# A change to a kernel

A Trainium2 kernel in raw Bass. Each change is traced through the code before it is run; then its result is given, and at the end why.

## The inputs

The reference program's inputs, by name, type and shape:

~~~text
x: float32 [16, 256, 256]
ctx_1024: float32 [16, 256, 256]
mask_BxS2_bk0: bool [16, 256]
L0_attn_ln1_w: float32 [256]
L0_attn_ln1_b: float32 [256]
L0_attn_q_w: float32 [256, 256]
L0_attn_q_b: float32 [256]
L0_attn_k_w: float32 [256, 256]
L0_attn_k_b: float32 [256]
L0_attn_v_w: float32 [256, 256]
L0_attn_v_b: float32 [256]
L0_attn_o_w: float32 [256, 256]
L0_attn_o_b: float32 [256]
L0_attn_ln2_w: float32 [256]
L0_attn_ln2_b: float32 [256]
L0_attn_fc_w: float32 [1024, 256]
L0_attn_fc_b: float32 [1024]
L0_attn_proj_w: float32 [256, 1024]
L0_attn_proj_b: float32 [256]
L0_xattn_Wq: float32 [256, 256]
L0_xattn_bq: float32 [256]
L0_xattn_Wk: float32 [256, 256]
L0_xattn_bk: float32 [256]
L0_xattn_Wv: float32 [256, 256]
L0_xattn_bv: float32 [256]
L0_xattn_Wo: float32 [256, 256]
L0_xattn_bo: float32 [256]
L0_ffn_ew: float32 [6, 3]
L0_ffn_act_w: float32 [6]
L0_ffn_We: float32 [20, 256, 256]
L0_ffn_be: float32 [20, 256]
L0_ffn_Wq: float32 [6, 256, 256]
L0_ffn_Wk: float32 [6, 256, 256]
L0_ffn_Wv: float32 [6, 256, 256]
L0_ffn_Wo: float32 [6, 256, 256]
L0_ffn_ln_g: float32 [256]
L0_ffn_ln_b: float32 [256]
L1_attn_Wq: float32 [256, 256]
L1_attn_Wv: float32 [256, 256]
L1_attn_q_norm_w: float32 [16, 16]
L1_attn_v_norm_w: float32 [16, 16]
L1_xattn_Wq: float32 [256, 256]
L1_xattn_bq: float32 [256]
L1_xattn_Wkv: float32 [512, 256]
L1_xattn_bkv: float32 [512]
L1_xattn_qn_w: float32 [16]
L1_xattn_qn_b: float32 [16]
L1_xattn_kn_w: float32 [16]
L1_xattn_kn_b: float32 [16]
L1_xattn_Wo: float32 [256, 256]
L1_xattn_bo: float32 [256]
L1_ffn_w_freq_real: float32 [256, 256]
L1_ffn_w_freq_imag: float32 [256, 256]
L1_ffn_bias: float32 [256]
~~~

## The kernel

This version passes the check below. Parts that the changes do not touch are left out, as marked.

~~~python
from contextlib import ExitStack
import numpy as np
import concourse.bass as bass
from concourse import mybir
F32 = mybir.dt.float32
BF16 = mybir.dt.bfloat16
U8 = mybir.dt.uint8
ALU = mybir.AluOpType
ACT = mybir.ActivationFunctionType
AX = mybir.AxisListType.X
P = 128
NB = 16
S = 256
D = 256
NS = 4
NC = D // P
NH = 16
DH = D // NH
FH = 8
NODES = 6
MAX_PREV = 5
WINDOW = 64
SPAN = P + WINDOW
MASKED = -1e30
EXP_SET = "natural_log_exp_and_others"
GELU_SET = "gelu_and_others"
def cell_plan():
    plan, first = [], 0
    for c in range(NODES):
        n = min(c + 1, MAX_PREV)
        plan.append(((first + n - 1, first, first + n // 2), (c - 1, c - n, c - n + n // 2)))
        first += n
    return plan
CELL = cell_plan()
W_LOADED = (["a_q", "a_k", "a_v", "a_o"] + [f"fc{j}" for j in range(4)] + [f"proj{j}" for j in range(4)]
# ... lines 36 to 38 left out
STREAMED = W_LOADED[:18]
RING = 5
W_GROUPS = {"c": (18, 30), "y": (30, 34)}
W_COMPUTED = [f"{n}{c}" for c in range(NODES) for n in ("cq", "ck", "cv")] + ["fourier"]
WSLOT = {n: RING + i for i, n in enumerate(W_LOADED[18:] + W_COMPUTED)}
USED_BY = {("a_qkv", 0): ("a_q",), ("a_qkv", 1): ("a_k",), ("a_qkv", 2): ("a_v",), ("a_o", 0): ("a_o",),
# ... lines 45 to 47 left out
W_SETUP = ["wr", "wi", "cos", "sin", "nsin"] + [f"{n}{c}" for c in range(NODES)
                                                for n in ("eqT", "ekT", "evT", "wq", "wk", "wv")]
NODE_LOADS = ("eqT", "wq", "ekT", "wk", "evT", "wv")
COLS = (["ln1_w", "ln1_b", "ln2_w", "ln2_b"] + [f"fc_b{j}" for j in range(4)] + ["x_bq", "x_bk", "x_bv"]
        + [f"{n}{c}" for c in range(NODES) for n in ("bq", "bk", "bv")]
        + ["r_vw", "r_qw", "y_qw", "y_qb", "y_kw", "y_kb", "y_bv"])
CSLOT = {n: i for i, n in enumerate(COLS)}
ROWS = ["a_qb", "a_kb", "a_vb", "a_ob", "proj_b", "x_bo", "ln_g", "ln_b", "y_bq", "y_bk", "y_bo", "f_b", "n5_b"]
RSLOT = {n: i for i, n in enumerate(ROWS)}
SLOTS = 10
X, CT, XT = 0, 1, 2
RAW, AGAIN, Z = 6, 7, 7
A_QKV, ELU, MIX, BIG1, BIG2 = (3, 4, 5), (6, 7), 6, (7, 8), (9, 2)
X1, Z2, HIDDEN = 4, 5, 6
X_K, X_V, X_Q = (3, 5), (6, 7), 8
HOME = {-1: XT, 0: 1, 1: 5, 2: 7, 3: 5, 4: XT, 5: 9}
C_K, C_V, C_Q = 3, 6, 8
SQUARES, R_Q, R_QT, R_V, STATE, R_OUT = (4, 7), 8, (4, 7), (6, 3), 8, 9
Y_K, Y_K_SQ, Y_KT, MASKS = 5, 7, (4, 7), 8
Y_Q, Y_Q_SQ, Y_QT, Y_V = 9, 5, (1, 5), (6, 3)
CTX = 9
NMT = {"x": 4, "c": 4, "y": 8}
OUT = 7
PIECES = 16
PH = NC * NH // PIECES
PT0 = NS * SLOTS
SETUP0 = (NS - 1) * SLOTS
SSLOT = {f"{n}{c}": SETUP0 + 6 * (c % 3) + j for c in range(NODES) for j, n in enumerate(NODE_LOADS)}
SSLOT.update({n: SETUP0 + j for j, n in enumerate(W_SETUP[:5] + ["arT", "aiT"])})
BANKS, PAIRS, HALVES, LONG = 8, 4, 2, 2
SINGLE = range(4, BANKS)
def quad(n):
    if n < 4:
        return "x", None, n // 2, n % 2
    if n < 16:
        return "c", (n - 4) // 2, (n - 4) % 2, None
    return "y", None, (n - 16) // 2, n % 2
def setup_steps():
    steps = []
    def do(engine, op, a, us, *needs, takes=(), frees=()):
        steps.append((engine, op, a, us, needs, takes, frees))
        return engine, op, a
    def folded(op, a, us, engine, out_us, *needs, also=()):
        p = do("PE", op, a, us, *needs, takes=("misc",))
        return do(engine, op, a, out_us, p, *also, frees=((p, 0),))
    w, node, cb, last, scale = {}, {}, [], {}, []
    def fold(c):
        node[c] = do("SP", "node", c, 4.8, *last.get(c - 3, ()))
        for j, n in enumerate("qkv"):
            folded("fold", (n, c), 1.8, "ACT" if j % 2 else "DVE", 0.6, node[c])
        cb.append(folded("cb", c, 4.8, "DVE", 0.2, node[c]))
        last[c] = tuple(("PE", "fold", (n, c)) for n in "qkv") + (("PE", "cb", c),)
# ... lines 100 to 116 left out
def entry_steps():
    steps = []
    def do(engine, op, a, us, *needs, takes=(), frees=()):
        steps.append((engine, op, a, us, needs, takes, frees))
        return engine, op, a
    def through(op, a, us, engine, out_us, *needs, also=()):
        p = do("PE", op, a, us, *needs, takes=("misc",))
        return do(engine, op, a, out_us, p, *also, frees=((p, 0),))
    def layer_norm(n, ready, *also):
        st = do("DVE", "ln_st", n, 1.0, ready)
        r = do("ACT", "ln_r", n, 0.42, st)
        return do("DVE", "ln_n", n, 0.66 if n != 5 else 1.7, r, *also)
    load = do("SP", "load", 0, 2.6)
    kept = do("DVE", "kept", 0, 0.9, load)
# ... lines 131 to 165 left out
    x_v = through("x_v", 0, 1.75, "ACT", 0.56, clear)
    x_q = through("x_q", 0, 1.75, "ACT", 0.72, x_t)
    xb = do("POOL", "x+x_bo", 0, 1.25, x_t, ("DVE", "ob", 0))
    st_done, nm_done = {}, {}
    def heads(n, q, k, v):
        kind, c, f, par = quad(n)
        b = do("PE", "s", n, 0.88 if kind != "x" else 1.4, q, k, *((nm_done[n - 2],) if n >= 2 else ()),
               takes=("score", "score"))
        maxed = [do("DVE", "s", (n, p), 1.13 if kind != "x" else 0.87, b, frees=((b, p),)) for p in range(2)]
        maxed = [do("DVE", "split", n, 0.36, *maxed)]
        b = do("PE", "nm", n, 0.22, *maxed, *((st_done[n - 2],) if n >= 2 else ()), takes=("misc",))
        nm_done[n] = b
        nm = do("ACT", "nm", n, 0.28, b, frees=((b, 0),))
        s = st_done[n] = do("PE", "st", n, 1.12 if kind != "x" else 1.6, nm, *((st_done[n - 1],) if par == 1 else ()),
                            *(("PE", "fold", (k, c)) for k in "qkv" for c in (4, 5)), ("PE", "cb", 4), ("PE", "cb", 5),
                            takes=("score", "score" if par == 1 else "kept", "half") + (("open",) if par == 0 else ()))
        e = [do("ACT", "exp", (n, p), 0.91 if kind != "x" else 0.7, s, frees=((s, p),)) for p in range(2)]
        pv = do("PE", "pv", n, 1.75 if kind != "x" else 1.6, *e, v, *((("PE", "pv", n - 1),) if par == 1 else ()),
                frees=((s, 2),))
        if par == 0:
            return pv
        if par is None:
            opened = ((s, "rest"),)
        else:
            opened = (st_done[n - 1], "rest"), (st_done[n - 1], 3)
        r = do("ACT", "norm", n, 0.75, pv, kept)
        return do("DVE", "norm", n, 0.34, r, frees=opened)
    done = [heads(n, x_q, x_k, x_v) for n in range(4)]
    x_o = through("x_o", 0, 1.75, "DVE", 0.66, done[1], done[3], also=(xb,))
    x = layer_norm(4, x_o)
# ... lines 196 to 198 left out
    def keys(c):
        ck[c] = through("ck", c, 1.75, "ACT", 0.72, node[CELL[c][1][1]], ("ACT", "fold", ("k", c)),
                        ("DVE", "cb", c), *((st_done[2 * c + 2], st_done[2 * c + 3]) if c else ()))
    def values(c):
        cv[c] = through("cv", c, 1.75, "ACT", 0.5, node[CELL[c][1][2]], ("DVE", "fold", ("v", c)),
                        *((("PE", "pv", 2 * c + 2), ("PE", "pv", 2 * c + 3)) if c else ()))
# ... lines 205 to 233 left out
    sums = []
# ... lines 235 to 248 left out
        pv = do("PE", "rpv", f, 1.35, state, m0, m1, *((("PE", "rpv", f - 1),) if f else ()), frees=((p0, 0),))
# ... lines 250 to 257 left out
    y_q = do("DVE", "y_qs", 0, 0.6, y_q)
    y_q = do("ACT", "y_qs", 0, 0.5, y_q)
    y_q = do("DVE", "y_qn", 0, 0.65, y_q)
    y_v = through("y_v", 0, 1.75, "ACT", 0.6, out[1])
    y_q = through("y_q_t", 0, 0.44, "ACT", 1.8, y_q, ("PE", "y_v", 0))
    yb = do("POOL", "x+y_bo", 0, 1.25, y_t)
    done = [heads(n, y_q, y_k, y_v) for n in range(16, 20)]
# ... lines 265 to 272 left out
def program_plan():
    setup = setup_steps()
    steps = setup + entry_steps()
    place = {t[:3]: n for n, t in enumerate(steps)}
    after, left, freed_by = [[] for _ in steps], [0] * len(steps), [[] for _ in steps]
    for n, (_, _, _, _, needs, _, frees) in enumerate(steps):
# ... lines 279 to 282 left out
    tail = [0.0] * len(steps)
    for n in reversed(range(len(steps))):
        tail[n] = steps[n][3] + 0.1 + max([tail[m] for m in after[n]], default=0.0)
    rng = np.random.default_rng(400381)
    lean = [0.3 * v for v in rng.random(len(steps))]
    tail = [t * (1 + 0.0 * v) for t, v in zip(tail, rng.random(len(steps)))]
    first, last = place["SP", "load", 0], place["DVE", "ln_n", 9]
    missing = {(i, n): left[n] for i in range(-1, NB) for n in range(len(steps))}
    cleared = place["PE", "four", 2]
    bank, half, long_held = [True] * BANKS, [True] * HALVES, [0]
    def pick(takes):
        bank_left, half_left, units = list(bank), list(half), []
        for kind in takes:
# ... lines 296 to 333 left out
    def kept_mode(n):
        return steps[n][0] != "PE" or shift.get(steps[n][1], "full") == mode[0]
# ... lines 336 to 339 left out
    while events:
        now = min(events)[0]
        for event in sorted(ev for ev in events if ev[0] <= now):
            _, what, i, n = event
            events.remove(event)
            if what == 0:
                waiting[steps[n][0]].append((i, -tail[n], n))
            elif what == 1:
                idle[i] = True
            else:
                mark(i, n, True)
        for e in waiting:
            blocked = set()
            for i, t, n in sorted(waiting[e], key=lambda w: (
                    ((2.5 if e == "SP" else 1.5) if w[0] < 0 else w[0]) + (0 if kept_mode(w[2]) else 0.8) + lean[w[2]], w[1], w[2])):
                if not idle[e]:
                    break
                _, op, a, us, _, takes, _ = steps[n]
# ... lines 358 to 395 left out
PLAN, STREAM = program_plan()
class Dry:
    def _self(self, *a, **k):
        return self
    matmul = transpose = activation = copy = preload_act_table_set = tensor_tensor = tensor_scalar = _self
    scalar_tensor_tensor = tensor_reduce = reciprocal = tensor_copy = bn_stats = bn_aggr = memset = _self
    affine_select = dma_start = wait_ge = then_inc = drain = _self
class Signal:
    def __init__(self, sem, step=1):
        self.sem, self.step, self.n = sem, step, 0
def build(nc, x, ctx_in, mask, w_all, w_setup, cols, rows, ew, act_w, out):
    ctx = ExitStack()
    with ctx:
        def sb(name, shape, dt=F32):
            return ctx.enter_context(nc.sbuf_tensor(name, shape, dt))
        def signal(name, step=1):
            return Signal(ctx.enter_context(nc.semaphore(name)), step)
        W = sb("weights", [P, RING + len(WSLOT), NC, D])
# ... lines 414 to 424 left out
        em = sb("em", [P, 2])
        m16 = sb("m16", [P, 2])
        eps = sb("eps", [P, 3])
        ones = sb("ones", [P, P])
        ones_bf = sb("ones_bf", [P, P], BF16)
        one_of = sb("one_of", [P, 2, 32])
        ewb = sb("ewb", [P, 3 * NODES])
        ews = sb("ews", [P, NODES, 3])
        actb = sb("actb", [P, NODES])
# ... lines 434 to 444 left out
        pair = [ctx.enter_context(nc.psum_tensor(f"banks{u}", [P, 2, 512], F32)) for u in range(PAIRS)]
# ... lines 446 to 463 left out
        vec = [signal(f"s_vector{s}") for s in range(NS)]
# ... lines 465 to 472 left out
        counted, home, half_of, before, streamed_to = {}, {}, {}, {}, {}
        def tell(sig, *key):
            sig.n += sig.step
            counted[key] = (sig.sem, sig.n)
            return sig.sem, sig.step
        def when(*key):
            return counted.get(key, (None, 1))
        def at(*key):
            return unit[home.get(key, 0)]
        def freed(*key):
            return evicted[home.get(key, 0)].sem, 1
        def wslot(name):
            return W[:, WSLOT[name] if name in WSLOT else streamed_to.get(name, 0), :, :]
        def wflat(name):
            return W[:, WSLOT[name], :, :].rearrange("p c n -> p (c n)")
        def sslot(name):
            return work[:, SSLOT[name], :].rearrange("p (c n) -> p c n", c=NC)
        def c_(name, c):
            return col[:, c, CSLOT[name]:CSLOT[name] + 1]
        def cpair(name):
            return col[:, :, CSLOT[name]]
        def r1(name):
            return row[:, RSLOT[name], :]
        def r_(name):
            return row[:, RSLOT[name], :].unsqueeze(1).broadcast_to([P, NC, D])
        def slot(s, i):
            return work[:, s * SLOTS + i, :].rearrange("p (c n) -> p c n", c=NC)
        def flat(s, i, n=1):
            return work[:, s * SLOTS + i:s * SLOTS + i + n, :].rearrange("p a n -> p (a n)")
        def by_head(s, i):
            return slot(s, i).rearrange("p c (h d) -> p (c h) d", d=DH)
        def parity(t, par):
            return t.rearrange("p c (j w d) -> p (c j) w d", w=2, d=DH)[:, :, par, :]
        def hstat(s, j):
            return small[s]["head"][:, j].rearrange("p c h -> p (c h)")
        def halves(t):
            return t[:, :].rearrange("p (c n) -> p c n", c=NC)
        def of_entry(dram, i):
            return dram[i].rearrange("(c p) n -> p c n", p=P)
        def pt(half, g, n=1):
            return work[:, PT0 + 4 * half + g:PT0 + 4 * half + g + n, :]
        def nmax(s, n, part=0):
            return small[s]["nmx"][:, n % 2].rearrange("p c (g r) -> p g c r", r=32)[:, :, :, part]
        def upper(t):
            return t.bitcast(BF16).rearrange("p (n h) -> p n h", h=2)[:, :, 1]
        def nmax_upper(s, n, part):
            return small[s]["nmx"].bitcast(BF16)[:, n % 2].rearrange("p c (g r h) -> p g c r h", r=32, h=2)[:, :, :, part, 1]
        def stored_nmax(s, n):
            return slot(s, NMT[quad(n)[0]])[:, n % 2, :]
        def queries(kind, kc):
            return slice(kc * WINDOW, kc * WINDOW + SPAN) if kind == "x" else slice(0, S)
        def operands(s, n):
            kind, c, f, par = quad(n)
            if kind == "x":
                return slot(s, X_Q), slot(s, X_K[par]), slot(s, X_V[par])
            if kind == "c":
                return slot(s, C_Q), slot(s, C_K), slot(s, C_V)
            return slot(s, Y_QT[par]), slot(s, Y_KT[par]), slot(s, Y_V[par])
        def ctx_out(s, n):
            kind, c, f, par = quad(n)
            return slot(s, CTX)[:, f, :]
        def mix_views(s, p):
            c, h = p // (PIECES // NC), (p % (PIECES // NC)) * PH
            q = slot(s, A_QKV[0])[:, c, :].rearrange("p (h d) -> p h d", d=DH)[:, h:h + PH, :]
            k = slot(s, A_QKV[1])[:, c, :].rearrange("p (h d) -> p h d", d=DH)
            v = slot(s, A_QKV[2])[:, c, :].rearrange("p (h d) -> p d h", d=DH)
            mix = slot(s, MIX)[:, c, :].rearrange("p (h g) -> p h g", g=NH)[:, h:h + PH, :]
            big1 = flat(s, BIG1[p % 2]).rearrange("p (h g d) -> p h g d", g=NH, d=DH)
            big2 = flat(s, BIG2[p % 2]).rearrange("p (h g d) -> p h g d", g=NH, d=DH)
            return q, k, v, mix, big1, big2
        LN = {1: (X, Z, 0), 2: (X1, Z2, 0), 3: (X, X, 0), 4: (X, X, 0), 5: (HOME[5], HOME[5], 1),
              6: (X, X, 0), 7: (X, X, 0), 8: (X, X, 0), 9: (X, OUT, 0)}
        LN_READY = {1: ("x",), 2: ("a_o",), 3: ("down",), 4: ("x_o",), 5: ("node", 5), 6: ("ln_n", 5),
                    7: ("r_o",), 8: ("y_o",), 9: ("f",)}
        FOURIER = (("arT", (("wr", "cos"), ("wi", "sin")), 1.0), ("aiT", (("wi", "cos"), ("wr", "nsin")), 1.0),
                   ("fourier", (("arT", "cos"), ("aiT", "nsin")), 1.0 / D))
        def tensor(e):
# ... lines 550 to 552 left out
            def once(*key):
                if key not in met:
                    met.add(key)
                    e.wait_ge(*when(*key))
            def arrived(*names):
                for w in names:
                    e.wait_ge(*when("streamed", w, i))
                    streamed_to[w] = STREAM[w, i][0]
            uses, holder, halves_used, picked = [0] * len(unit), [None] * BANKS, [None] * HALVES, []
            def take(kind, *key):
                u = picked.pop(0) + (0 if kind == "score" else PAIRS)
                banks = (2 * u, 2 * u + 1) if kind == "score" else (u - PAIRS,)
                for b in banks:
                    if holder[b] and (b % 2 == 0 or kind != "score" or holder[b] != holder[b - 1]):
                        e.wait_ge(evicted[holder[b][0]].sem, holder[b][1])
                uses[u] += 1
                for b in banks:
                    holder[b] = (u, uses[u])
                counted[key], home[key] = (evicted[u].sem, uses[u]), u
                return unit[u]
            def book(i, n):
                half = picked.pop(0)
                half_of[i, n], before[i, n] = half, halves_used[half]
                halves_used[half] = (i, n)
            def transposes(b, src):
                for f in range(NC):
                    for c in range(NC):
                        ins = e.transpose(b[:, f * 256 + c * P:f * 256 + c * P + P],
                                          src[:, c, f * P:f * P + P], ident[:, :])
                return ins
            def tokens(b, w, xin, start=True, stop=True, closed=True):
                for m in range(NC):
                    for k in range(NC):
                        ins = e.matmul(b[:, m * 256:m * 256 + 256], xin[:, k, m * P:m * P + P],
                                       wslot(w)[:, k, :], start=(k == 0 and (m == 0 or closed)) if start else False,
                                       stop=(k == NC - 1 and (m == NC - 1 or closed)) if stop else False)
                return ins
            def features(b, w, xin, start=True, stop=True, closed=True):
                for m in range(NC):
                    for k in range(NC):
                        ins = e.matmul(b[:, m * 256:m * 256 + 256], wslot(w)[:, k, m * P:m * P + P],
                                       xin[:, k, :], start=(k == 0 and (m == 0 or closed)) if start else False,
                                       stop=(k == NC - 1 and (m == NC - 1 or closed)) if stop else False)
                return ins
            def banded(b, count):
                for j in range(count):
                    e.matmul(b[j // 2][:, j % 2, :].rearrange("p (c n) -> p c n", c=NC)[:, :, 0:SPAN], ident_bf[:, :],
                             band[:, :, :], start=True, stop=False)
            def product(b, pairs):
                for m in range(NC):
                    k = 0
                    for left, right in pairs:
                        for kc in range(NC):
                            ins = e.matmul(b[:, m * 256:m * 256 + 256], sslot(left)[:, kc, m * P:m * P + P],
                                           sslot(right)[:, kc, :], start=(k == 0), stop=(k == NC * len(pairs) - 1))
                            k += 1
                return ins
            for i, op, a, units in PLAN["PE"]:
# ... lines 611 to 753 left out
                elif op == "st":
# ... lines 755 to 761 left out
                    for kc in range(NC):
# ... lines 763 to 768 left out
                        for g in range(4):
# ... lines 770 to 772 left out
                            if kc == NC - 1 and g == 1:
                                ins.then_inc(*tell(pe[s], "st mm", a, 0, i))
                    ins.then_inc(*tell(pe[s], "st mm", a, 1, i))
                elif op == "pv":
                    kind, c, f, par = quad(a)
                    q, k, v = operands(s, a)
                    e.wait_ge(*when("exp", a, 0, i))
                    e.wait_ge(*when("exp", a, 1, i))
                    if kind == "c":
                        e.wait_ge(*when("cv", c, i))
                    elif par == 0:
                        e.wait_ge(*when(f"{kind}_v", i))
                    first, last = par in (0, None), par in (1, None)
                    if first:
                        picked[:] = [2 * home["exp", a, 1, i]]
                        take("ctx", "norm", a + (kind != "c"), i)
                    b = at("norm", a if last else a + 1, i)
                    half = half_of[i, a]
                    for what in range(2):
                        for kc in range(NC):
                            for g in range(4):
                                left = (v[:, kc, 128 * f + 32 * g:128 * f + 32 * g + 32] if what == 0
                                        else one_of[:, par, :] if par is not None else ones[:, 0:32])
                                right = pt(half, g)[:, 0, :]
                                qq = queries(kind, kc)
                                cut = SPAN if kind == "x" and kc and first else qq.stop
                                for lo, hi in ((qq.start, cut), (cut, qq.stop))[:1 + (cut < qq.stop)]:
                                    ins = e.matmul(b[32 * g:32 * g + 32, what * 256 + lo:what * 256 + hi], left,
                                                   right[:, kc * 256 + lo - qq.start:kc * 256 + hi - qq.start],
                                                   start=(first and what == 0 and kc == 0),
                                                   stop=(last and what == 1 and kc == NC - 1),
                                                   tile_position=(0, 32 * g))
                    ins.then_inc(*tell(pe[s], "pv mm", a, i))
                elif op == "x_o":
                    e.wait_ge(*when("norm", 1, i))
                    e.wait_ge(*when("norm", 3, i))
                    arrived("x_o")
                    tokens(take("misc", "x_o", i), "x_o", slot(s, CTX)).then_inc(*tell(pe[s], "x_o mm", i))
                elif op == "c_t":
# ... lines 812 to 910 left out
                elif op == "y_q":
                    e.wait_ge(*when("y_t", i))
                    once("centred", "y_q", NH)
                    tokens(take("misc", "y_q raw", i), "y_q", slot(s, XT)).then_inc(*tell(pe[s], "y_q mm", i))
                elif op == "y_q_t":
                    e.wait_ge(*when("y_q", i))
                    transposes(take("misc", "y_q_t", i), slot(s, Y_Q)).then_inc(*tell(pe[s], "y_q_t mm", i))
                elif op == "y_v":
                    e.wait_ge(*when("rout", 1, i))
                    tokens(take("misc", "y_v", i), "y_v", slot(s, CT)).then_inc(*tell(pe[s], "y_v mm", i))
                elif op == "y_o":
                    e.wait_ge(*when("norm", 17, i))
                    e.wait_ge(*when("norm", 19, i))
                    tokens(take("misc", "y_o", i), "y_o", slot(s, CTX)).then_inc(*tell(pe[s], "y_o mm", i))
                elif op == "f_t":
                    e.wait_ge(*when("ln_n", 8, i))
                    transposes(take("misc", "f_t", i), slot(s, X)).then_inc(*tell(pe[s], "f_t mm", i))
                elif op == "f":
                    e.wait_ge(*when("f_t", i))
                    once("four", 2)
                    tokens(take("misc", "f", i), "fourier", slot(s, XT)).then_inc(*tell(pe[s], "f mm", i))
        def vector(e):
            e.wait_ge(*when("selected"))
            e.tensor_reduce(mine[:, :], blocks[:, :, :], AX, ALU.add).then_inc(*tell(setup_vec, "mine"))
            e.tensor_reduce(m16[:, :], mark[:, :, :], AX, ALU.add).then_inc(*tell(setup_vec, "m16"))
            e.wait_ge(*when("mine"))
            e.tensor_reduce(em[:, :], mine[:, :].rearrange("p (a b) -> p b a", b=2), AX, ALU.add).then_inc(
                *tell(setup_vec, "em"))
            e.wait_ge(*when("m16"))
            e.tensor_scalar(m16big[:, :], m16[:, :], -MASKED, None, ALU.mult)
            e.wait_ge(*when("em"))
            e.wait_ge(*when("vectors"))
            e.tensor_copy(ews[:, :, :].rearrange("p c i -> p (c i)"), ewb[:, :]).then_inc(*tell(setup_vec, "ews"))
            e.wait_ge(*when("ews"))
            e.tensor_scalar(ews[:, :, 0], ews[:, :, 0], float(1.0 / np.sqrt(D // FH)), None, ALU.mult).then_inc(
                *tell(setup_vec, "scales"))
            e.tensor_copy(one_of[:, :, :].rearrange("p w (a d) -> p w a d", d=DH)[:, 0, 0, :], ones[:, 0:DH])
            e.tensor_copy(one_of[:, :, :].rearrange("p w (a d) -> p w a d", d=DH)[:, 1, 1, :], ones[:, 0:DH])
            for par in range(2):
                e.tensor_scalar(xbk[:, par, :], cpair("x_bk"), em[:, par:par + 1], None, ALU.mult)
                e.tensor_scalar(rqw[:, par, :], cpair("r_qw"), em[:, par:par + 1], None, ALU.mult)
# ... lines 952 to 954 left out
                e.tensor_scalar(yqb[:, par:par + 1], c_("y_qb", 0), em[:, par:par + 1], 0.25, ALU.mult, ALU.mult)
            e.tensor_scalar(xbq[:, :], cpair("x_bq"), 0.25, None, ALU.mult).then_inc(*tell(setup_vec, "masked"))
            e.wait_ge(*when("masked"))
            e.tensor_tensor(yqb[:, :], yqb[:, :], m16[:, :], ALU.add)
# ... lines 959 to 961 left out
            def once(*key):
                if key not in met:
                    met.add(key)
                    e.wait_ge(*when(*key))
            for i, op, a, _ in PLAN["DVE"]:
# ... lines 967 to 998 left out
                        e.tensor_reduce(ws, t, AX, ALU.add).then_inc(*tell(setup_vec, "sums", a, n))
# ... lines 1000 to 1011 left out
                    e.tensor_reduce(t["kept"][:, 0:1], t["mrow8"][:, :], AX, ALU.max).then_inc(*tell(vec[s], "kept", i))
# ... lines 1013 to 1015 left out
                    e.tensor_scalar(t["kept"][:, 2:3], t["kept"][:, 0:1], t["kept"][:, 1:2], -1.0, ALU.mult, ALU.mult
                                    ).then_inc(*tell(vec[s], "minus kept", i))
# ... lines 1018 to 1087 left out
                elif op == "s":
# ... lines 1089 to 1091 left out
                    if n >= 2 and p == 0:
                        e.wait_ge(*when("nm mm", n - 2, i))
                    w = SPAN if kind == "x" else S
                    b = at("max", n, p, i)[:, :, :].rearrange("p j (c n) -> p j c n", c=NC)[:, :, :, 0:w]
# ... lines 1096 to 1105 left out
                elif op == "norm":
                    e.wait_ge(*when("inverse sums", a, i))
                    kind, c, f, par = quad(a)
                    e.tensor_tensor(ctx_out(s, a), at("norm", a, i)[:, 0:S], ctx_out(s, a), ALU.mult).then_inc(
                        *freed("norm", a, i))
                elif op == "co" and a == NODES - 1:
                    e.wait_ge(*when("node mm", a, i))
                    once("n5")
                    e.tensor_tensor(slot(s, HOME[a]), halves(at("node", a, i)), r_("n5_b"), ALU.add).then_inc(
# ... lines 1115 to 1119 left out
                elif op == "r_sc":
# ... lines 1121 to 1126 left out
                    else:
                        scale = hstat(s, a).rearrange("p (j w) -> p j w", w=2)
                        e.wait_ge(*when("cleared again", i))
                        for par in range(2):
                            ins = e.tensor_tensor(parity(slot(s, R_V[par]), par), parity(src, par),
# ... lines 1132 to 1181 left out
        def scalar(e):
            table = [None]
            def use(name):
                if table[0] != name:
                    e.preload_act_table_set(name)
                    table[0] = name
# ... lines 1188 to 1191 left out
            def once(*key):
                if key not in met:
                    met.add(key)
                    e.wait_ge(*when(*key))
            def affine(src, dst, w, bias):
                for c in range(NC):
                    ins = e.activation(dst[:, c, :], halves(src)[:, c, :], ACT.Identity,
                                       scale=w(c) if w else 1.0, bias=bias(c) if bias else 0.0)
                return ins
            def rstd(s, var, lnv, out_, e_, scale, *key):
                use(EXP_SET)
                e.activation(lnv, var, ACT.Ln, bias=eps[:, e_:e_ + 1], scale=scale).then_inc(
                    *tell(act[s], "log variance", *key))
                e.wait_ge(*when("log variance", *key))
                return e.activation(out_, lnv, ACT.Exp, scale=-0.5)
            for i, op, a, _ in PLAN["ACT"]:
# ... lines 1208 to 1264 left out
                    ins.then_inc(*freed("x_k", i))
                elif op in ("x_v", "y_v"):
                    e.wait_ge(*when(f"{op} mm", i))
                    e.wait_ge(*(when("cleared", i) if op == "x_v" else when("rpv mm", 1, i)))
                    for par in range(2):
                        ins = e.activation(parity(slot(s, (X_V if op == "x_v" else Y_V)[par]), par), parity(halves(at(op, i)), par),
                                           ACT.Copy)
# ... lines 1272 to 1276 left out
                elif op == "nm":
                    e.wait_ge(*when("nm mm", a, i))
                    if a >= 2:
                        e.wait_ge(*when("st mm", a - 2, 1, i))
                    e.activation(stored_nmax(s, a), at("nm", a, i)[:, 0:S], ACT.Copy).then_inc(*freed("nm", a, i))
                elif op == "exp":
                    n, p = a
                    kind, c, f, par = quad(n)
                    use(EXP_SET)
                    e.wait_ge(*when("st mm", n, p, i))
                    if p == 0 and before.get((i, n)):
                        ii, nn = before[i, n]
                        e.wait_ge(*(when("pv mm", nn, ii) if not isinstance(nn, str) else when("rpv mm", int(nn[1]), ii)))
                    for c in (4, 5):
                        for k in "qkv":
# ... lines 1292 to 1295 left out
                    dst = pt(half_of.get((i, n), 0), 2 * p, 2).rearrange("p j (c n) -> p j c n", c=NC)[:, :, :, 0:w]
                    e.activation(dst, src, ACT.Exp).then_inc(*freed("exp", n, p, i))
                elif op == "norm":
                    kind, c, f, par = quad(a)
                    use(EXP_SET)
                    e.wait_ge(*when("pv mm", a, i))
                    e.activation(ctx_out(s, a), at("norm", a, i)[:, S:2 * S], ACT.Ln).then_inc(
                        *tell(act[s], "log sums", a, i))
                    e.wait_ge(*when("log sums", a, i))
                    if kind == "y":
                        e.wait_ge(*when("minus kept", i))
                    e.activation(ctx_out(s, a), ctx_out(s, a), ACT.Exp,
                                 scale=t["kept"][:, 2:3] if kind == "y" else -1.0).then_inc(
                        *tell(act[s], "inverse sums", a, i))
                elif op in ("cq", "ck"):
                    e.wait_ge(*when(f"{op} mm", a, i))
                    once("cb", a)
                    if op == "ck" and a:
                        e.wait_ge(*when("st mm", 2 * a + 2, 1, i))
                        e.wait_ge(*when("st mm", 2 * a + 3, 1, i))
                    dst = slot(s, C_Q if op == "cq" else C_K)
                    affine(at(op, a, i), dst, None, lambda c: cb[:, "qk".index(op[1]), a, c:c + 1]).then_inc(
                        *freed(op, a, i))
                elif op == "cv":
                    e.wait_ge(*when("cv mm", a, i))
                    if a:
                        e.wait_ge(*when("pv mm", 2 * a + 2, i))
                        e.wait_ge(*when("pv mm", 2 * a + 3, i))
                    e.activation(flat(s, C_V), at("cv", a, i)[:, :], ACT.Copy).then_inc(*freed("cv", a, i))
                elif op == "co" and a < NODES - 1:
                    e.wait_ge(*when("node mm", a, i))
# ... lines 1327 to 1361 left out
                elif op == "y_q_t":
                    e.wait_ge(*when("y_q_t mm", i))
                    e.wait_ge(*when("y_v mm", i))
                    for par in range(2):
                        ins = affine(at("y_q_t", i), slot(s, Y_QT[par]), lambda c: yqw[:, par:par + 1],
                                     lambda c: yqb[:, par:par + 1])
                    ins.then_inc(*freed("y_q_t", i))
        def gpsimd(e):
# ... lines 1370 to 1373 left out
            e.memset(same_head[:, :], 1.0)
            e.memset(ones[:, :], 1.0)
            e.memset(ones_bf[:, :], 1.0)
            e.memset(one_of[:, :, :], 0.0)
            e.memset(mark[:, :, :], 0.0)
            e.memset(blocks[:, :, :], 1.0)
            for s in range(NS):
                e.memset(small[s]["nmx"][:, :, :, :], 0.0)
            e.memset(eps[:, 0:1], 1e-5)
            e.memset(eps[:, 1:2], 1e-6)
            e.memset(eps[:, 2:3], 1e-8).then_inc(*tell(setup_pool, "filled"))
            e.wait_ge(*when("filled"))
            for m in (ident, ident_bf):
                e.affine_select(out=m[:, :], in_=m[:, :], compare_op=ALU.not_equal, fill=1.0, base=0,
# ... lines 1388 to 1411 left out
            def once(*key):
                if key not in met:
                    met.add(key)
                    e.wait_ge(*when(*key))
            for i, op, a, _ in PLAN["POOL"]:
# ... lines 1417 to 1450 left out
                elif op == "x+x1":
# ... lines 1452 to 1454 left out
                    e.wait_ge(*when("x+proj_b", i))
                    e.tensor_tensor(flat(s, X), flat(s, X), flat(s, X1), ALU.add).then_inc(
                        *tell(pool[s], "x+x1", i))
                elif op == "clear":
                    e.wait_ge(*when("down mm", 1, i))
                    e.memset(flat(s, X_V[0]), 0.0)
                    e.memset(flat(s, X_V[1]), 0.0).then_inc(*tell(pool[s], "cleared", i))
                elif op == "clear2":
                    e.wait_ge(*when("pv mm", 14, i))
                    e.wait_ge(*when("pv mm", 15, i))
                    e.memset(flat(s, R_V[0]), 0.0)
                    e.memset(flat(s, R_V[1]), 0.0).then_inc(*tell(pool[s], "cleared again", i))
                elif op in ("x+x_bo", "x+ln_b", "x+y_bo", "x+f_b"):
                    e.wait_ge(*{"x+x_bo": when("x_t mm", i), "x+ln_b": when("node mm", -1, i),
                                "x+y_bo": when("y_t mm", i), "x+f_b": when("f_t mm", i)}[op])
                    if op == "x+x_bo":
                        once("ob")
                    e.tensor_tensor(slot(s, X), slot(s, X), r_(op[2:]), ALU.add).then_inc(*tell(pool[s], op, i))
        def sync(e):
            def operand(name, sig, *key):
                e.dma_start(sslot(name), w_setup[W_SETUP.index(name)].rearrange("(c p) n -> p c n", p=P)).then_inc(
                    *tell(sig, *key))
            def used_by(w, i):
                if w == "x_o" and i < 0:
                    return ("ob mm",)
                if w in ("a_q", "a_k", "a_v"):
                    return "a_qkv mm", ("a_q", "a_k", "a_v").index(w), i
                if w in ("r_q", "r_v"):
                    return "r_qv mm", ("r_q", "r_v").index(w), i
                if w[:2] == "fc":
                    return "fc mm", int(w[2]), i
                if w[:4] == "proj":
                    return "down mm", int(w[4]) // 2, i
                return f"{w} mm", i
# ... lines 1489 to 1551 left out
def kernel(**inputs):
# ... lines 1553 to 1562 left out
    col = {"ln1_w": a["L0_attn_ln1_w"], "ln1_b": a["L0_attn_ln1_b"], "ln2_w": a["L0_attn_ln2_w"],
           "ln2_b": a["L0_attn_ln2_b"], "x_bq": a["L0_xattn_bq"], "x_bk": a["L0_xattn_bk"], "x_bv": a["L0_xattn_bv"],
           "r_vw": a["L1_attn_v_norm_w"].reshape(D), "r_qw": a["L1_attn_q_norm_w"].reshape(D), "y_qw": np.tile(a["L1_xattn_qn_w"], NH),
           "y_qb": np.tile(a["L1_xattn_qn_b"], NH), "y_kw": np.tile(a["L1_xattn_kn_w"], NH),
           "y_kb": np.tile(a["L1_xattn_kn_b"], NH), "y_bv": bkv[D:]}
# ... lines 1568 to 1590 left out
    for name, v in arrays.items():
        v = np.ascontiguousarray(v)
        given[f"in_{name}"] = v
        args.append(nc.dram_tensor(f"in_{name}", v.shape, mybir.dt.from_np(v.dtype), kind="ExternalInput").ap())
    args.append(nc.dram_tensor("out_0", (NB, S, D), F32, kind="ExternalOutput").ap())
# ... lines 1596 to 1599 left out
~~~

## The check

Each version is built for the chip and then run in the instruction-level simulator with its race detector on. The run must end, and the outputs must be finite and agree with the reference within bounds. A version can fail by a data race, a semaphore race, a deadlock, NaN or inf, wrong values, a read of memory that it has not written, or a refusal by the build. The simulator fills memory that was never written with NaN and refuses most reads of bytes that still belong to an earlier tile. The race detector takes semaphore waits and drains, with what follows from them, as order. Queue order serves between TensorE's matmuls and transposes, except in the row-tile case below; on another engine it does not order a compute instruction's write after an earlier compute instruction's read, whatever the distance. It also counts as data races, when nothing orders them, two engines on one PSUM bank and 32-partition quadrant, reads included; two matmuls from different row tiles of one tiling mode into one bank and quadrant; and two Pool instructions in which different Q7 cores both read or both write the same 16 partitions, the cores being counted from each operand's start partition. A wait on an engine's compute instruction covers its earlier compute instructions. Most reads of SBUF or PSUM bytes last written under another tensor's name are refused, padding included.

## Change 1, to the kernel above

~~~diff
--- before.py
+++ after.py
@@ -74,6 +74,7 @@
 SETUP0 = (NS - 1) * SLOTS
 SSLOT = {f"{n}{c}": SETUP0 + 6 * (c % 3) + j for c in range(NODES) for j, n in enumerate(NODE_LOADS)}
 SSLOT.update({n: SETUP0 + j for j, n in enumerate(W_SETUP[:5] + ["arT", "aiT"])})
+SWAP = [(lane + DH) % 32 for lane in range(32)]
 BANKS, PAIRS, HALVES, LONG = 8, 4, 2, 2
 SINGLE = range(4, BANKS)
 def quad(n):
@@ -166,7 +167,7 @@
     x_v = through("x_v", 0, 1.75, "ACT", 0.56, clear)
     x_q = through("x_q", 0, 1.75, "ACT", 0.72, x_t)
     xb = do("POOL", "x+x_bo", 0, 1.25, x_t, ("DVE", "ob", 0))
-    st_done, nm_done = {}, {}
+    st_done, nm_done, part = {}, {}, {}
     def heads(n, q, k, v):
         kind, c, f, par = quad(n)
         b = do("PE", "s", n, 0.88 if kind != "x" else 1.4, q, k, *((nm_done[n - 2],) if n >= 2 else ()),
@@ -180,14 +181,18 @@
                             *(("PE", "fold", (k, c)) for k in "qkv" for c in (4, 5)), ("PE", "cb", 4), ("PE", "cb", 5),
                             takes=("score", "score" if par == 1 else "kept", "half") + (("open",) if par == 0 else ()))
         e = [do("ACT", "exp", (n, p), 0.91 if kind != "x" else 0.7, s, frees=((s, p),)) for p in range(2)]
-        pv = do("PE", "pv", n, 1.75 if kind != "x" else 1.6, *e, v, *((("PE", "pv", n - 1),) if par == 1 else ()),
+        pv = do("PE", "pv", n, 1.75 if kind == "c" else 0.9, *e, v, *((("PE", "pv", n - 1),) if par == 1 else ()),
                 frees=((s, 2),))
         if par == 0:
+            part[n] = do("ACT", "part", n, 0.7, pv)
             return pv
         if par is None:
             opened = ((s, "rest"),)
         else:
             opened = (st_done[n - 1], "rest"), (st_done[n - 1], 3)
+            sums = do("DVE", "sums", n, 1.35, pv, part[n - 1], frees=opened)
+            r = do("ACT", "norm", n, 0.75, sums, kept)
+            return do("DVE", "norm", n, 0.34, r)
         r = do("ACT", "norm", n, 0.75, pv, kept)
         return do("DVE", "norm", n, 0.34, r, frees=opened)
     done = [heads(n, x_q, x_k, x_v) for n in range(4)]
@@ -258,7 +263,8 @@
     y_q = do("DVE", "y_qs", 0, 0.6, y_q)
     y_q = do("ACT", "y_qs", 0, 0.5, y_q)
     y_q = do("DVE", "y_qn", 0, 0.65, y_q)
-    y_v = through("y_v", 0, 1.75, "ACT", 0.6, out[1])
+    filled = do("POOL", "fill", 0, 1.1, ("PE", "rpv", 1))
+    y_v = through("y_v", 0, 1.75, "ACT", 0.6, out[1], also=(filled,))
     y_q = through("y_q_t", 0, 0.44, "ACT", 1.8, y_q, ("PE", "y_v", 0))
     yb = do("POOL", "x+y_bo", 0, 1.25, y_t)
     done = [heads(n, y_q, y_k, y_v) for n in range(16, 20)]
@@ -283,9 +289,6 @@
     tail = [0.0] * len(steps)
     for n in reversed(range(len(steps))):
         tail[n] = steps[n][3] + 0.1 + max([tail[m] for m in after[n]], default=0.0)
-    rng = np.random.default_rng(400381)
-    lean = [0.3 * v for v in rng.random(len(steps))]
-    tail = [t * (1 + 0.0 * v) for t, v in zip(tail, rng.random(len(steps)))]
     first, last = place["SP", "load", 0], place["DVE", "ln_n", 9]
     missing = {(i, n): left[n] for i in range(-1, NB) for n in range(len(steps))}
     cleared = place["PE", "four", 2]
@@ -351,7 +354,7 @@
         for e in waiting:
             blocked = set()
             for i, t, n in sorted(waiting[e], key=lambda w: (
-                    ((2.5 if e == "SP" else 1.5) if w[0] < 0 else w[0]) + (0 if kept_mode(w[2]) else 0.8) + lean[w[2]], w[1], w[2])):
+                    ((2.5 if e == "SP" else 1.5) if w[0] < 0 else w[0]) + (0 if kept_mode(w[2]) else 0.5), w[1], w[2])):
                 if not idle[e]:
                     break
                 _, op, a, us, _, takes, _ = steps[n]
@@ -399,7 +402,7 @@
         return self
     matmul = transpose = activation = copy = preload_act_table_set = tensor_tensor = tensor_scalar = _self
     scalar_tensor_tensor = tensor_reduce = reciprocal = tensor_copy = bn_stats = bn_aggr = memset = _self
-    affine_select = dma_start = wait_ge = then_inc = drain = _self
+    affine_select = dma_start = stream_shuffle = wait_ge = then_inc = drain = _self
 class Signal:
     def __init__(self, sem, step=1):
         self.sem, self.step, self.n = sem, step, 0
@@ -427,7 +430,6 @@
         eps = sb("eps", [P, 3])
         ones = sb("ones", [P, P])
         ones_bf = sb("ones_bf", [P, P], BF16)
-        one_of = sb("one_of", [P, 2, 32])
         ewb = sb("ewb", [P, 3 * NODES])
         ews = sb("ews", [P, NODES, 3])
         actb = sb("actb", [P, NODES])
@@ -531,6 +533,8 @@
         def ctx_out(s, n):
             kind, c, f, par = quad(n)
             return slot(s, CTX)[:, f, :]
+        def pair_sums(s, n):
+            return slot(s, XT)[:, quad(n)[2], :]
         def mix_views(s, p):
             c, h = p // (PIECES // NC), (p % (PIECES // NC)) * PH
             q = slot(s, A_QKV[0])[:, c, :].rearrange("p (h d) -> p h d", d=DH)[:, h:h + PH, :]
@@ -788,24 +792,25 @@
                         take("ctx", "norm", a + (kind != "c"), i)
                     b = at("norm", a if last else a + 1, i)
                     half = half_of[i, a]
-                    for what in range(2):
+                    for what in range(2 if kind == "c" else 1):
                         for kc in range(NC):
                             for g in range(4):
                                 left = (v[:, kc, 128 * f + 32 * g:128 * f + 32 * g + 32] if what == 0
-                                        else one_of[:, par, :] if par is not None else ones[:, 0:32])
+                                        else ones[:, 0:32])
                                 right = pt(half, g)[:, 0, :]
                                 qq = queries(kind, kc)
-                                cut = SPAN if kind == "x" and kc and first else qq.stop
+                                to = (what if kind == "c" else par) * S
+                                cut = SPAN if kind == "x" and kc else qq.stop
                                 for lo, hi in ((qq.start, cut), (cut, qq.stop))[:1 + (cut < qq.stop)]:
-                                    ins = e.matmul(b[32 * g:32 * g + 32, what * 256 + lo:what * 256 + hi], left,
+                                    ins = e.matmul(b[32 * g:32 * g + 32, to + lo:to + hi], left,
                                                    right[:, kc * 256 + lo - qq.start:kc * 256 + hi - qq.start],
-                                                   start=(first and what == 0 and kc == 0),
-                                                   stop=(last and what == 1 and kc == NC - 1),
+                                                   start=(what == 0 and kc == 0),
+                                                   stop=((to == S or kind != "c") and kc == NC - 1 and hi == qq.stop),
                                                    tile_position=(0, 32 * g))
                     ins.then_inc(*tell(pe[s], "pv mm", a, i))
                 elif op == "x_o":
-                    e.wait_ge(*when("norm", 1, i))
-                    e.wait_ge(*when("norm", 3, i))
+                    e.wait_ge(*when("weighed", 1, i))
+                    e.wait_ge(*when("weighed", 3, i))
                     arrived("x_o")
                     tokens(take("misc", "x_o", i), "x_o", slot(s, CTX)).then_inc(*tell(pe[s], "x_o mm", i))
                 elif op == "c_t":
@@ -919,8 +924,8 @@
                     e.wait_ge(*when("rout", 1, i))
                     tokens(take("misc", "y_v", i), "y_v", slot(s, CT)).then_inc(*tell(pe[s], "y_v mm", i))
                 elif op == "y_o":
-                    e.wait_ge(*when("norm", 17, i))
-                    e.wait_ge(*when("norm", 19, i))
+                    e.wait_ge(*when("weighed", 17, i))
+                    e.wait_ge(*when("weighed", 19, i))
                     tokens(take("misc", "y_o", i), "y_o", slot(s, CTX)).then_inc(*tell(pe[s], "y_o mm", i))
                 elif op == "f_t":
                     e.wait_ge(*when("ln_n", 8, i))
@@ -944,8 +949,6 @@
             e.wait_ge(*when("ews"))
             e.tensor_scalar(ews[:, :, 0], ews[:, :, 0], float(1.0 / np.sqrt(D // FH)), None, ALU.mult).then_inc(
                 *tell(setup_vec, "scales"))
-            e.tensor_copy(one_of[:, :, :].rearrange("p w (a d) -> p w a d", d=DH)[:, 0, 0, :], ones[:, 0:DH])
-            e.tensor_copy(one_of[:, :, :].rearrange("p w (a d) -> p w a d", d=DH)[:, 1, 1, :], ones[:, 0:DH])
             for par in range(2):
                 e.tensor_scalar(xbk[:, par, :], cpair("x_bk"), em[:, par:par + 1], None, ALU.mult)
                 e.tensor_scalar(rqw[:, par, :], cpair("r_qw"), em[:, par:par + 1], None, ALU.mult)
@@ -1106,8 +1109,23 @@
                 elif op == "norm":
                     e.wait_ge(*when("inverse sums", a, i))
                     kind, c, f, par = quad(a)
-                    e.tensor_tensor(ctx_out(s, a), at("norm", a, i)[:, 0:S], ctx_out(s, a), ALU.mult).then_inc(
+                    if kind == "c":
+                        e.tensor_tensor(ctx_out(s, a), at("norm", a, i)[:, 0:S], ctx_out(s, a), ALU.mult).then_inc(
+                            *freed("norm", a, i))
+                    else:
+                        e.wait_ge(*when("norm", a, i))
+                        e.tensor_tensor(ctx_out(s, a), ctx_out(s, a), pair_sums(s, a), ALU.mult).then_inc(
+                            *tell(vec[s], "weighed", a, i))
+                elif op == "sums":
+                    e.wait_ge(*when("pv mm", a, i))
+                    e.wait_ge(*when("even part", a - 1, i))
+                    odd, total, out = at("norm", a, i)[:, S:2 * S], pair_sums(s, a), ctx_out(s, a)
+                    e.scalar_tensor_tensor(total, odd, em[:, 0:1], total, ALU.mult, ALU.add).then_inc(
+                        *tell(vec[s], "sums", a, i))
+                    e.scalar_tensor_tensor(out, odd, em[:, 1:2], out, ALU.mult, ALU.add).then_inc(
                         *freed("norm", a, i))
+                    e.wait_ge(*when("sums", a, i))
+                    e.stream_shuffle(total, total, SWAP).then_inc(*tell(vec[s], "swapped", a, i))
                 elif op == "co" and a == NODES - 1:
                     e.wait_ge(*when("node mm", a, i))
                     once("n5")
@@ -1265,7 +1283,7 @@
                     ins.then_inc(*freed("x_k", i))
                 elif op in ("x_v", "y_v"):
                     e.wait_ge(*when(f"{op} mm", i))
-                    e.wait_ge(*(when("cleared", i) if op == "x_v" else when("rpv mm", 1, i)))
+                    e.wait_ge(*when("cleared" if op == "x_v" else "filled", i))
                     for par in range(2):
                         ins = e.activation(parity(slot(s, (X_V if op == "x_v" else Y_V)[par]), par), parity(halves(at(op, i)), par),
                                            ACT.Copy)
@@ -1298,15 +1316,23 @@
                 elif op == "norm":
                     kind, c, f, par = quad(a)
                     use(EXP_SET)
-                    e.wait_ge(*when("pv mm", a, i))
-                    e.activation(ctx_out(s, a), at("norm", a, i)[:, S:2 * S], ACT.Ln).then_inc(
-                        *tell(act[s], "log sums", a, i))
+                    if kind == "c":
+                        e.wait_ge(*when("pv mm", a, i))
+                        inv, total = ctx_out(s, a), at("norm", a, i)[:, S:2 * S]
+                    else:
+                        e.wait_ge(*when("swapped", a, i))
+                        inv = total = pair_sums(s, a)
+                    e.activation(inv, total, ACT.Ln).then_inc(*tell(act[s], "log sums", a, i))
                     e.wait_ge(*when("log sums", a, i))
                     if kind == "y":
                         e.wait_ge(*when("minus kept", i))
-                    e.activation(ctx_out(s, a), ctx_out(s, a), ACT.Exp,
-                                 scale=t["kept"][:, 2:3] if kind == "y" else -1.0).then_inc(
+                    e.activation(inv, inv, ACT.Exp, scale=t["kept"][:, 2:3] if kind == "y" else -1.0).then_inc(
                         *tell(act[s], "inverse sums", a, i))
+                elif op == "part":
+                    e.wait_ge(*when("pv mm", a, i))
+                    even = at("norm", a + 1, i)[:, 0:S]
+                    e.activation(pair_sums(s, a), even, ACT.Copy, scale=em[:, 1:2])
+                    e.activation(ctx_out(s, a), even, ACT.Copy, scale=em[:, 0:1]).then_inc(*tell(act[s], "even part", a, i))
                 elif op in ("cq", "ck"):
                     e.wait_ge(*when(f"{op} mm", a, i))
                     once("cb", a)
@@ -1374,7 +1400,6 @@
             e.memset(same_head[:, :], 1.0)
             e.memset(ones[:, :], 1.0)
             e.memset(ones_bf[:, :], 1.0)
-            e.memset(one_of[:, :, :], 0.0)
             e.memset(mark[:, :, :], 0.0)
             e.memset(blocks[:, :, :], 1.0)
             for s in range(NS):
@@ -1457,8 +1482,13 @@
                         *tell(pool[s], "x+x1", i))
                 elif op == "clear":
                     e.wait_ge(*when("down mm", 1, i))
-                    e.memset(flat(s, X_V[0]), 0.0)
-                    e.memset(flat(s, X_V[1]), 0.0).then_inc(*tell(pool[s], "cleared", i))
+                    e.memset(flat(s, X_V[0]), 1.0)
+                    e.memset(flat(s, X_V[1]), 1.0).then_inc(*tell(pool[s], "cleared", i))
+                elif op == "fill":
+                    e.wait_ge(*when("rpv mm", 0, i))
+                    e.wait_ge(*when("rpv mm", 1, i))
+                    e.memset(flat(s, Y_V[0]), 1.0)
+                    e.memset(flat(s, Y_V[1]), 1.0).then_inc(*tell(pool[s], "filled", i))
                 elif op == "clear2":
                     e.wait_ge(*when("pv mm", 14, i))
                     e.wait_ge(*when("pv mm", 15, i))
~~~

### Trace

1. Hunks in order.
 - `SWAP`: a lane table that moves each 32-lane index by DH=16.
 - `heads`: new ACT step `part` for even n and new DVE step `sums` for odd n. `frees` moves from DVE `norm` to `sums`, and the pv cost drops.
 - Plan: new POOL step `fill`. `y_v` eviction needs it. `lean` and the random numbers are removed, and the mode bias is 0.5.
 - `Dry` gains `stream_shuffle`; buffer `one_of` is removed.
 - `pair_sums`: slot XT (2), chunk f.
 - PE `pv`: one pass for x and y, columns `to = par*S`, new start/stop and `cut`. `x_o` and `y_o` wait on "weighed".
 - DVE: the two `one_of` copies go; `norm` is split; `sums` is new.
 - ACT: `x_v`/`y_v` wait, `norm` is split, `part` is new.
 - POOL: the `one_of` memset goes, `clear` fills 1.0, `fill` is new on Y_V (6, 3).

2. Is the arithmetic right? `parity(slot, par)` writes 16 of each 32 columns; the others hold 1.0. For n even, quadrant g gets lanes 0-15 = the even head's weighted values and lanes 16-31 = the even head's sum. For n odd, lanes 0-15 = the odd sum and lanes 16-31 = the odd values. `part` gives out = even·em0 and total = even·em1. `sums` adds odd·em1 to out and odd·em0 to total. Total then holds the odd sum low and the even sum high, and SWAP (0→16, 16→0) puts each beside its values, whichever direction the table is read. This assumes em0 marks the low 16 lanes, as its use in `xbk` and `rqw` with `par` suggests. The values are right.

3. Do the accumulation flags hold? Kind x, par 0, kc=0: lo..hi = 0..192, start=True, clears the bank's bits in quadrant g. kc=1: qq = 64..256, cut = 192; columns 64..192 add, and 192..256 find clear bits and overwrite. Par 1: kc=0 writes 256..448 with start=True, which clears the bits over the whole bank, columns 0..256 included. The Trainium skill's PSUM page says only bits are cleared, not data, and the even product is already complete. Then 320..448 add and 448..512 overwrite. For kind c, what=0 starts and what=1 begins on clear bits at 256. Values survive.

4. Which bank do the two products share? At even a, `first` holds: `picked[:] = [2 * home["exp", a, 1, i]]` and `take("ctx", "norm", a + (kind != "c"), i)`. With home 1, for example, u = 2+4 = 6, bank 2. The even pv uses `at("norm", a + 1, i)`; the odd pv uses `at("norm", a, i)` with its own a, the same key. For n=0 and n=1 both are key ("norm", 1, i), bank 2, columns 0..255 and 256..511. Both write all four quadrants.

5. Who now touches that bank between the two? `part` at a=0: waits `when("pv mm", 0, i)`, then two activations read `at("norm", 1, i)[:, 0:S]`: ACT reading bank 2, all quadrants. The second one increments "even part". The order of the first product before `part` is held.

6. Is the odd pv ordered after `part`? Its waits are printed in full: `when("exp", a, 0, i)` and `when("exp", a, 1, i)`; the v wait only falls under `elif par == 0`. `take` is not called for odd, so no evicted wait either. "even part" is waited only in DVE `sums`: `e.wait_ge(*when("even part", a - 1, i))`, which also waits on the odd pv. The plan's needs agree: pv n needs `*e, v` and ("PE","pv",n-1), not `part[n-1]`.

7. Could the exp waits cover it? Exp of n=1 is on ACT, so if the ACT queue held `part` 0 before exp (1, 1), the wait would cover the read. Nothing forces that. Exp 1 needs st 1; st 1 needs nm 1 and st 0, not pv 0. PE may run st 0, st 1, pv 0, with st 1 ready while ACT still makes exp 0 (two of 0.7 us). Then ACT has exp (1,0), exp (1,1) ready before pv 0 ends, and `part` 0 follows them. The sequence is then exp (1,1) → pv 1 on PE beside `part` 0 on ACT, both released with no mutual wait. There are four x/y pairs per entry and 16 entries, 64 chances; `pick` and parts of `program_plan` are left out, so the exact order is not read, but keeping `part` first in all 64 would be accident. Both halves of P^T and separate score banks exist so that the two st steps can overlap.

8. Does different columns help? Odd writes 256..511 while ACT reads 0..255. The Trainium skill's PSUM page states that TensorE write against a ScalarE read on one bank and quadrant collides even at disjoint columns. The check counts that as a data race. This is followed to a failure.

9. Is XT free for `pair_sums`? Kind x: s 0 waits on x_q and x_k evictions, pv 0 waits on x_v, so the XT readers have finished before `part` 0. Kind y: the raw y_q product precedes y_q_t, s 16 and pv 16. `f_t` follows ln_n 8, after y_o waits weighed 17 and 19. Closed by those waits.

10. CTX (9) against Y_Q (9): `y_q_t mm` precedes y_q_t's ACT eviction, which s 16 needs. Closed.

11. `fill`: slots 6 and 3 are R_V; it waits rpv mm 0 and 1. y_v waits `("filled", i)`, distinct from the setup key ("filled",). The two memsets touch different slots. Closed.

12. DVE `sums`: one PSUM input (`odd`), the other SBUF, legal. The shuffle waits "sums"; ACT Ln waits "swapped"; DVE `norm` waits the evicted count for `out` and "inverse sums" for the other operand. `sums` frees the bank after its last PSUM read. Closed. `weighed` 1 and 3 cover what x_o reads.

13. Weighing: values, flags, slots and operands hold. The one fault is that pv of odd n writes the bank that `part` of n-1 reads, with no wait between them. It depends on the ACT order in the plan, but 64 pairs make at least one unordered pair very likely. The race detector is expected to report a PSUM bank conflict between a pv matmul and a `part` activation.

Verdict before the run: it fails with a data race (chance of passing: 13 in 100).

### Result

The version failed with a data race.

~~~text
PsumBankConflict: PSUM bank conflict (core 0): PE WRITE(banks1) and the earlier Activation READ(banks1) both use PSUM bank 2, partitions 0-31, and nothing orders them: the earlier instruction is Activation instruction #75 and engine PE is only synchronized with Activation instructions through #73.
Prior Instruction I-34070 : ACT Activation out=[dt.float32@work_set+4864:[[24576, 128], [1, 256]]] in=[dt.float32@banks1_set:[[1024, 128], [1, 256]], 0, dt.float32@em_set:[[2, 128], [1, 1]], 0] func=ActivationFunctionType.Copy  update:S[s_scalar0]++1
Current Instruction I-711 :  PE Matmult wait:S[s_evicted2]>=3 out=[dt.float32@banks1_set+256:[[1024, 32], [1, 192]]] in=[dt.float32@work_set+20480:[[24576, 128], [1, 192]], dt.float32@work_set+3712:[[24576, 128], [1, 32]]] start_tensor_calc=True stop_tensor_calc=False tile_size=(128, 32) tile_position=(0, 0) 
~~~

## Trying a fix

Steps 6 and 7 found it. Activation #75 is `part` 2 writing CTX chunk 1 (`work_set+4864`); I-711 is pv 3 (`banks1_set+256`, left operand `work_set+3712`), synchronized only through #73. The repair needs the PE wait and the matching plan need, against deadlock.

~~~diff
--- before.py
+++ after.py
@@ -182,5 +182,6 @@
                             takes=("score", "score" if par == 1 else "kept", "half") + (("open",) if par == 0 else ()))
         e = [do("ACT", "exp", (n, p), 0.91 if kind != "x" else 0.7, s, frees=((s, p),)) for p in range(2)]
-        pv = do("PE", "pv", n, 1.75 if kind == "c" else 0.9, *e, v, *((("PE", "pv", n - 1),) if par == 1 else ()),
+        pv = do("PE", "pv", n, 1.75 if kind == "c" else 0.9, *e, v,
+                *((("PE", "pv", n - 1), part[n - 1]) if par == 1 else ()),
                 frees=((s, 2),))
         if par == 0:
@@ -787,4 +788,6 @@
                     elif par == 0:
                         e.wait_ge(*when(f"{kind}_v", i))
+                    else:
+                        e.wait_ge(*when("even part", a - 1, i))
                     first, last = par in (0, None), par in (1, None)
                     if first:
~~~

The wait on "even part" covers both activations of `part`, so each odd x or y product starts after the bank's read. The need `part[n - 1]` makes the plan place `part` before that product, so no cycle should arise. The wait adds no bank and no space. The new need reorders the plan, and left-out planner lines or a second race hidden by the first remain the risk; both look moderate. Chance of passing: 80 in 100.

The patched version passed the check.

The run confirms that the "even part" wait orders each odd x or y product after the two `part` reads, and that no second fault shows in the check; it was not run on a chip. The patch cures the fault. It gives up the overlap of `part` with the odd product. The plan need `part[n - 1]` was not tested alone, so the deadlock that it guards against is not proven. How the planner places the steps rests partly on lines that are left out.

## Why change 1 failed

The rule that decides the case comes from the check and from the Trainium skill's PSUM page: two engines on one PSUM bank and 32-partition quadrant need an order, and disjoint columns do not help. Before the change the readers of the two products were the `norm` steps, which follow the odd `pv`. By that page, overlap on a chip raises `PSUM_COLLISION` and the colliding read mostly returns wrong data (not run).

The trace in hindsight. Steps 6 and 7 decided it, and both hold. The message is about n=2 and n=3, where steps 4 to 7 took n=0 and n=1 as the example; the same lines give both pairs their order. Step 7 left the plan's actual order to likelihood, since `pick` and parts of `program_plan` are left out; the result settles that an unordered pair occurs. Step 2 assumed which lanes `em` marks; the failing run settled nothing there, but the patched version keeps the same `em` arithmetic and its outputs agree with the reference.

To carry over. When a new reader on another engine is placed between two TensorE writes that share a PSUM bank and quadrant, check that waits order the second write after that reader, directly or through other waits, even if the columns are disjoint.
